# A change to a kernel

A Trainium2 kernel in raw Bass. Each change is traced through the code before it is run; then its result is given, and at the end why.

## The inputs

The reference program's inputs, by name, type and shape:

~~~text
x: float32 [8, 256, 1024]
ctx_4096: float32 [8, 256, 1024]
L0_attn_q_weight: float32 [1024, 1024]
L0_attn_q_scale: float32 [1024]
L0_attn_k_weight: float32 [256, 1024]
L0_attn_k_scale: float32 [256]
L0_attn_v_weight: float32 [256, 1024]
L0_attn_v_scale: float32 [256]
L0_attn_o_weight: float32 [1024, 1024]
L0_attn_o_scale: float32 [1024]
L0_xattn_Wq_d: float32 [1024, 128]
L0_xattn_W_qk: float32 [128, 1024]
L0_xattn_Wkv_d: float32 [1024, 64]
L0_xattn_Wv_u: float32 [64, 1024]
L0_ffn_U1: float32 [1024, 256]
L0_ffn_V1: float32 [256, 5504]
L0_ffn_U2: float32 [2752, 256]
L0_ffn_V2: float32 [256, 1024]
L0_ffn_b1: float32 [5504]
L0_ffn_b2: float32 [1024]
~~~

## The kernel

This version passes the check below. Parts that the changes do not touch are left out, as marked.

~~~python
from contextlib import ExitStack
import concourse.bass as bass
from concourse import mybir
F32 = mybir.dt.float32
F32R = mybir.dt.float32r
F16 = mybir.dt.float16
ALU = mybir.AluOpType
ACT = mybir.ActivationFunctionType
AX = mybir.AxisListType
BATCH, SEQ, D = 8, 256, 1024
P = 128
TOK = BATCH * SEQ
KB = D // P
GT = 512
NG = TOK // GT
TILES = GT // P
GB = GT // SEQ
QT = SEQ // P
HEADS, KV_HEADS = 32, 8
HD = D // HEADS
REP = HEADS // KV_HEADS
KVD = KV_HEADS * HD
XH, XD = 16, 64
XPAIRS = XH // 2
LQ = 128
INTER, RANK = 2752, 256
RB = RANK // P
FB = (INTER + P - 1) // P
# ... lines 29 to 35 stand in the diff
        self.nc, self.ctx = nc, ctx
        self.queue = {e: [] for e in self.ENGINES}
        self.done = {e: ctx.enter_context(nc.semaphore(f"{e}_done")) for e in self.ENGINES[:4]}
        self.count = {e: 0 for e in self.ENGINES}
        self.gate = {e: [] for e in self.ENGINES}
        self.lanes = []
    def op(self, engine, build, waits=(), signal=True):
        waits = self.gate[engine] + list(waits)
# ... lines 44 to 50 left out
    def lane(self, name):
        lane = [self.ctx.enter_context(self.nc.semaphore(name)), 0]
        self.lanes.append(lane)
        return lane
    def dma(self, lane, out, in_, waits=()):
        waits = self.gate["sync"] + list(waits)
        self.gate["sync"] = []
        lane[1] += 16
        self.queue["sync"].append((waits, lambda e: e.dma_start(out, in_), lane[0], 16))
        return (lane[0], lane[1])
    def phase_end(self, apart=()):
        last = [(self.done[e], self.count[e]) for e in self.ENGINES[:4] if self.count[e]]
        last += [(lane[0], lane[1]) for lane in self.lanes if lane[1] and lane not in apart]
        for e in self.ENGINES[1:]:
            self.gate[e] = list(last)
    def emit(self, engine, eng):
        passed = {}
        for waits, build, sem, by in self.queue[engine]:
            for token in waits:
                if token is not None and passed.get(id(token[0]), 0) < token[1]:
                    eng.wait_ge(token[0], token[1])
                    passed[id(token[0])] = token[1]
            ins = build(eng)
            if sem is not None:
# ... lines 75 to 88 stand in the diff
    ctx = ExitStack()
    q = Queues(nc, ctx)
    pe = lambda f, waits=(), signal=False: q.op("tensor", f, waits, signal)
    act = lambda f, waits=(), signal=True: q.op("scalar", f, waits, signal)
    dve = lambda f, waits=(), signal=True: q.op("vector", f, waits, signal)
    pool = lambda f, waits=(), signal=True: q.op("gpsimd", f, waits, signal)
    def sb(name, shape, dt, where=ctx):
        return where.enter_context(nc.sbuf_tensor(name, shape, dt))
    x1 = nc.dram_tensor("x1_scratch", [TOK, D], F32, kind="Internal").ap()
    x2 = nc.dram_tensor("x2_scratch", [TOK, D], F32, kind="Internal").ap()
    rows = lambda a, tile: a[tile * P:(tile + 1) * P, :]
    ident = sb("ident", [P, P], F32)
# ... lines 101 to 104 left out
    xin = Ring(xin_bufs)
    xin_lane = [q.lane(f"xin{i}_loaded") for i in range(3)]
    xres = Ring([sb(f"x_res{i}", [P, D], F32) for i in range(2)])
    xres_lanes = [q.lane(f"x_res{i}_loaded") for i in range(2)]
    store_lanes = [q.lane(f"x_res{i}_stored") for i in range(2)]
# ... lines 110 to 116 left out
    bank = [ctx.enter_context(nc.psum_tensor(f"bank{i}", [P, GT], F32)) for i in range(8)]
# ... lines 118 to 120 left out
    proj = Ring(bank[6:8])
# ... lines 122 to 124 left out
    ident_ok = pool(lambda e: e.tensor_copy(ident16[:, :], ident[:, :]), [c1])
    ones_ok = pool(lambda e: e.memset(ones[:, :], 1.0))
    half_ok = pool(lambda e: e.memset(neg_half[:, :], -0.5))
    def load_rows(src, waits=()):
        buf, users, k = xin.take()
        return buf, k, q.dma(xin_lane[k], buf[:, :], src, list(users) + list(waits))
    def layernorm(buf, k, loaded):
        st, users, sk = bn.take()
        t = [dve(lambda e, i=i: e.bn_stats(st[:, 6 * i:6 * i + 6], buf[:, GT * i:GT * (i + 1)]),
                 [loaded] + users) for i in range(2)]
        t = dve(lambda e: e.bn_aggr(st[:, 12:14], st[:, 0:12]), t)
        dve(lambda e: e.tensor_scalar(st[:, 12:13], st[:, 12:13], -1.0, None, ALU.mult), [t], False)
        t = dve(lambda e: e.tensor_scalar(st[:, 14:15], st[:, 13:14], LN_EPS, None, ALU.add), [t])
        t = pool(lambda e: e.tensor_tensor(st[:, 15:16], st[:, 14:15], neg_half[:, :], ALU.pow), [t, half_ok])
        t = pool(lambda e: e.tensor_scalar(buf[:, :], buf[:, :], st[:, 12:13], st[:, 15:16], ALU.add, ALU.mult), [t])
        bn.used(sk, t)
        return t
    def transpose_tile(src, ready, hi, lo, m, waits, used):
        pieces = []
        for half in range(2):
            def mm(half=half):
# ... lines 146 to 152 left out
                def split():
                    J3 = J[:, :].rearrange("p (k n) -> p k n", k=4)
                    dst = lambda a: a[:, 4 * half:4 * half + 4, m * P:(m + 1) * P]
                    th = act(lambda e: e.activation(dst(hi), J3, ACT.Copy), [t] + waits)
                    tl = dve(lambda e: e.tensor_tensor(dst(lo), J3, as_f32(dst(hi)), ALU.subtract), [th] + waits)
# ... lines 158 to 168 left out
        S, users, sk = scores.take()
# ... lines 170 to 184 left out
    def turn_stage(Pb, pk, te):
        T, users, tk = turned.take()
        for kt in range(QT):
            for qt in range(QT):
                t = pe(lambda e, kt=kt, qt=qt: e.transpose(
                    T[:, kt * SEQ + qt * P:kt * SEQ + (qt + 1) * P],
                    Pb[:, qt * SEQ + kt * P:qt * SEQ + (kt + 1) * P], ident[:, :]),
# ... lines 192 to 200 stand in the diff
        turned.used(tk, t)
        return PT, ptk, t
    AHEAD = 3
    def attention(units, side_work):
        heads = [(u, i) for u in units for i in range(u["heads"])]
        scored, soft, ready, rest = {}, {}, {}, []
        def score(n):
            if n < len(heads):
                u, i = heads[n]
                if i == 0:
                    u.update(u.pop("make")())
                    u["begin"]()
                scored[n] = score_stage(lambda S, w: u["scores"](i, S, w), u["scale"])
        def exp(n):
            if n < len(heads):
                u, i = heads[n]
# ... lines 217 to 219 left out
            score(n)
        exp(0)
        finish = []
        for n in range(len(heads) + 1):
            score(n + AHEAD)
# ... lines 225 to 231 stand in the diff
            for piece in side_work(n):
                r = piece()
                if r:
                    rest.append(r)
            if finish:
                finish.pop(0)()
            if n >= 1:
                u, i = heads[n - 1]
                s = u["set"]
                if i % s == s - 1:
                    u["values"](i // s, [ready.pop(n - s + j) for j in range(s)])
# ... lines 243 to 248 left out
    NSC = (2 * D + 2 * KVD) // P
    QB, VB, OB = KB, KB + KVD // P, KB + 2 * KVD // P
    sc_rows = sb("scale_rows", [NSC, P], F32, mem)
    sc = sb("scale_cols", [P, NSC], F32, mem)
# ... lines 253 to 263 left out
    qst = Ring([sb(f"q_stack{i}", [P, REP, GT], F32R, mem) for i in range(2)])
    OT_hi = sb("attnT_hi", [P, KB, GT], F32R, mem)
    OT_lo = sb("attnT_lo", [P, KB, GT], F32R, mem)
    r_all = sb("recip_all", [P, 4, REP, HD], F32, mem)
    R_sb = sb("recipT", [P, GT], F32, mem)
    OTn = sb("attnT", [P, GT], F32, mem)
    sc_lane = q.lane("scales_loaded")
    st_lanes = [q.lane(f"stack{i}_loaded") for i in range(2)]
    k_lanes = [q.lane(f"k_stack{i}_loaded") for i in range(2)]
    zeroed = []
    t = None
# ... lines 275 to 282 stand in the diff
    def sign_pieces(src, tile, idx, dst, at):
        box = {}
        c = slice(idx, idx + 1)
        def load():
            box["w"], box["k"], box["loaded"] = load_rows(rows(src, tile))
        def mean():
            sg, sgu, box["sk"] = sign_ring.take()
            box["sg"] = sg
            t = act(lambda e: e.activation(sg[:, :], box["w"][:, :], ACT.Abs, accum_out=abs_sum[:, c]),
                    [box["loaded"]] + sgu)
# ... lines 293 to 299 left out
        def mm():
            J, users, jk = proj.take()
# ... lines 302 to 313 left out
        last = None
# ... lines 315 to 333 left out
        loads, norms, turns, shared = [], [], [], {}
# ... lines 335 to 355 left out
    def split_scaled(J, jk, t, idx):
        b, bu, bk = hl.take()
        c = chan[:, idx:idx + 1]
        th = act(lambda e: e.activation(b[:, 0, :], J[:, :], ACT.Copy, scale=c), [t, chan_ok[idx]] + bu)
        tl = dve(lambda e: e.scalar_tensor_tensor(b[:, 1, :], J[:, :], c, b[:, 0, :].bitcast(F32),
# ... lines 361 to 387 left out
    def v_piece(pair):
        def mm():
            J, users, jk = proj.take()
            for i in range(2):
                m = 2 * pair + i
                for kb in range(KB):
                    for part in (hT_hi, hT_lo):
                        last = kb == KB - 1 and part is hT_lo
                        t = pe(lambda e, i=i, m=m, kb=kb, part=part, last=last: e.matmul(
                            J[:, i * KVD:(i + 1) * KVD], part[:, kb, m * P:(m + 1) * P], sW[:, kb, D + KVD:D + 2 * KVD],
                            start=kb == 0 and part is hT_hi, stop=last),
                            hT_ready + users + [signs_ok[VB], signs_ok[VB + 1]], last and i == 1)
            hT_users.append(t)
            def rest():
                cvb = cv[:, :].rearrange("p (o n) -> p o n", o=1).to_broadcast([P, 2, KVD])
                t2 = dve(lambda e: e.tensor_tensor(vall[:, 2 * pair:2 * pair + 2, :],
                                                   J[:, :].rearrange("p (o n) -> p o n", o=2), cvb, ALU.mult),
                         [t, cv_ok[0]] + v_users)
                proj.used(jk, t2)
                v_ready.append(t2)
# ... lines 408 to 414 stand in the diff
                box["J"] = proj.take()
            J, users, jk = box["J"]
            for kb in range(c * KB // n_chunks, (c + 1) * KB // n_chunks):
                for part in (hT_hi, hT_lo):
                    last = kb == KB - 1 and part is hT_lo
                    t = pe(lambda e, kb=kb, part=part, last=last: e.matmul(
                        J[:, :], sW[:, kb, tq * P:(tq + 1) * P], part[:, kb, :],
                        start=kb == 0 and part is hT_hi, stop=last), hT_ready + users + [signs_ok[tq]], last)
            if c < n_chunks - 1:
                return None
            hT_users.append(t)
            def rest():
                b, bk, th, tl = split_scaled(J, jk, t, tq)
                st, su, sk = qst.take()
                lane = st_lanes[sk]
                for part, tok, at in ((0, th, (0, 2)), (1, tl, (1,))):
                    for a in at:
                        for i in range(REP):
                            t2 = q.dma(lane, st[a * HD:(a + 1) * HD, i, :].bitcast(F32),
                                       b[i * HD:(i + 1) * HD, part, :].bitcast(F32), [tok] + su + zeroed)
                hl.used(bk, t2)
                q_ready[g, tq] = (st, sk, t2)
            return rest
        return [lambda c=c: chunk(c) for c in range(n_chunks)]
    OT_ready = {}
    def self_unit(g, tq):
# ... lines 441 to 445 left out
        def mk_scores(i, S, waits):
            b, r = divmod(i, REP)
            st, sk, ready = box["q"]
            for a in range(QT):
                t = pe(lambda e, a=a: e.matmul(S[:, a * SEQ:(a + 1) * SEQ],
                                               st[:, r, b * SEQ + a * P:b * SEQ + (a + 1) * P],
                                               kst[:, tq, b * SEQ:(b + 1) * SEQ], start=True, stop=True),
                       waits + zeroed + [ready, kst_ready[tq // (P // HD)]] + box["su"], a == QT - 1)
# ... lines 454 to 460 left out
        def values(b, pts):
            if b == 0:
                box["O"], box["ou"], box["ok"] = attn.take()
            O = box["O"]
            for kt in range(QT):
                for r in range(REP):
                    PT, ptk, tp = pts[r]
                    t = pe(lambda e, kt=kt, r=r, PT=PT: e.matmul(
                        O[r * HD:(r + 1) * HD, b * SEQ:(b + 1) * SEQ], vall[:, b * QT + kt, tq * HD:(tq + 1) * HD],
                        PT[:, kt * SEQ:(kt + 1) * SEQ], start=kt == 0, stop=kt == QT - 1,
                        tile_position=(0, r * HD)), [tp] + v_ready + box["ou"], kt == QT - 1)
                    if kt == QT - 1:
                        probT.used(ptk, t)
            box["o_t"] = t
        def end():
            s = box["sums"]
            t = dve(lambda e: e.reciprocal(s[:, :, :], s[:, :, :]), [box["exp"]])
            t = pool(lambda e: e.tensor_scalar(
                r_all[:, :, :, :].rearrange("p a r d -> p (a r) d"),
                s[:, :, :].rearrange("p a (r o) -> p (a r) o", o=1).to_broadcast([P, 4 * REP, HD]),
# ... lines 481 to 487 stand in the diff
                t2 = pe(lambda e, a=a: e.transpose(J[:, a * P:(a + 1) * P],
                                                   r_all[:, a, :, :].rearrange("p r d -> p (r d)"), ident[:, :]),
                        [t] + users, a == 3)
            r_users.append(t2)
            t3 = act(lambda e: e.activation(R_sb[:, :], J[:, :], ACT.Copy), [t2] + R_users)
            proj.used(jk, t3)
            t4 = dve(lambda e: e.tensor_tensor(OTn[:, :], box["O"][:, :], R_sb[:, :], ALU.mult),
                     [t3, box["o_t"]] + OTn_users)
            R_users[:] = [t4]
            attn.used(box["ok"], t4)
            t5 = pool(lambda e: e.tensor_scalar(OT_hi[:, tq, :], OTn[:, :], 1.0, 0.0, ALU.mult, ALU.add),
                      [t4] + OT_users)
            t6 = pool(lambda e: e.tensor_tensor(OT_lo[:, tq, :], OTn[:, :], OT_hi[:, tq, :].bitcast(F32),
                                                ALU.subtract), [t5] + OT_users)
            OTn_users[:] = [t6]
            OT_ready[tq] = t6
            if tq == KV_HEADS - 1:
                v_users.clear()
                v_users.append(box["o_t"])
        u.update(begin=begin, scores=mk_scores, sums=sums, values=values, end=end, box=box)
# ... lines 508 to 511 left out
        ready = {}
# ... lines 513 to 548 left out
    x1_stored = {}
    cv_ok, co_ok = [None], [None]
    signs_q = [sign_pieces(wq, i, i, sW, i * P) for i in range(KB)]
# ... lines 552 to 556 left out
    loads, norms, turns = ln_pieces(0)
# ... lines 558 to 567 left out
        for piece in items[k][1] if k < len(items) else ():
            piece()
        for piece in items[k - 1][2] if k else ():
# ... lines 571 to 578 left out
    def kvq_pieces(g):
# ... lines 580 to 586 left out
        return {"k": [k_piece(kt) for kt in range(KVD // P)], "v": [v_piece(i) for i in range(TILES // 2)],
                "q": [whole(q_pieces(g, tq)) for tq in range(2)]}
    new = kvq_pieces(0)
    run(new["k"][0])
    run(new["q"][0])
    cv_ok[0] = scale_all(VB, KVD // P, cv)
    for piece in (new["v"][0], new["v"][1], new["q"][1], new["k"][1]):
        run(piece)
# ... lines 595 to 621 stand in the diff
        o_loads, o_work = o_pieces(g)
        last = KV_HEADS - 1
        plan.setdefault((last, 5), []).append(o_loads[0])
        plan.setdefault((last, 7), []).append(o_loads[1])
        if g + 1 < NG:
            loads, norms, turns = ln_pieces(g + 1)
            for i, piece in ((1, loads[0]), (2, loads[1]), (3, loads[2]), (4, norms[0]), (6, norms[1])):
                plan.setdefault((last, i), []).append(piece)
        late = attention(units, lambda n: plan.get(divmod(n, GB * REP), []))
        if g == 0:
            co_ok[0] = scale_all(OB, KB, co)
        if g + 1 < NG:
# ... lines 634 to 636 left out
            order = [norms[2], turns[0][0], turns[0][1], *late, loads[3], turns[1][0], turns[1][1], o_work[0], turns[2][0],
                     turns[2][1], norms[3], o_work[1], o_loads[2], turns[3][0], turns[3][1], o_work[2], new["k"][0],
# ... lines 639 to 641 left out
            for piece in order:
                run(piece)
        else:
            for f in late:
                f()
            for i, piece in enumerate(o_work):
# ... lines 648 to 658 stand in the diff
    actT = Ring([(sb(f"actT_hi{i}", [P, KB, GT], F32R, mem), sb(f"actT_lo{i}", [P, KB, GT], F32R, mem))
                 for i in range(2)])
    wqd = [sb(f"wq_down_{n}", [P, KB, LQ], F32R, mem) for n in ("hi", "lo")]
    wqk = [sb(f"w_qk_{n}", [P, XH * XD], F32R, mem) for n in ("hi", "lo")]
    wkv = [sb(f"wkv_down_{n}", [P, KB, 2, XD], F32R, mem) for n in ("hi", "lo")]
    wvu = sb("wv_up", [P, XH * XD], F32R, mem)
    cq = sb("cq_hi_lo", [P, 2, GT], F32R, mem)
    ckv = Ring([sb(f"ckv{i}", [P, 2, GT], F32R, mem) for i in range(2)])
    xv = sb("xv_all", [P, TILES, XH * XD], F32, mem)
    hl = Ring([sb(f"xhi_lo{i}", [P, 2, GT], F32R, mem) for i in range(2)])
    xst = Ring([sb(f"xq_stack{i}", [P, 2, GT], F32R, mem) for i in range(3)])
    xg = sb("x_group", [P, TILES, D], F32, mem)
# ... lines 671 to 674 left out
    x2_lanes = [q.lane(f"x2_stored{j}") for j in range(XPAIRS)]
    def split_weight(hi, lo, shape_view, waits):
        th = pool(lambda e: e.tensor_scalar(hi, shape_view, 1.0, 0.0, ALU.mult, ALU.add), waits)
        tl = dve(lambda e: e.tensor_tensor(lo, shape_view, hi.bitcast(F32), ALU.subtract), [th])
        return [th, tl]
    raw_lanes = [q.lane(f"raw_weights{i}_loaded") for i in range(4)]
    raw_qd = xg[:, 0, :].rearrange("p (k n) -> p k n", k=KB)
    raw_kvd = xg[:, 1, 0:KB * XD].rearrange("p (k n) -> p k n", k=KB)
    t_qd = q.dma(raw_lanes[0], raw_qd, wq_d.rearrange("(k p) n -> p k n", p=P))
    t_kvd = q.dma(raw_lanes[1], raw_kvd, wkv_d.rearrange("(k p) n -> p k n", p=P))
# ... lines 685 to 699 stand in the diff
        proj.used(jk, tl)
        return [th, tl]
    def down_three(J, users, w, parts, ready):
        n = 0
        for kb in range(KB):
            for wp, ap in ((0, 0), (0, 1), (1, 0)):
                last = kb == KB - 1 and wp == 1
                t = pe(lambda e, kb=kb, wk=w(wp, kb), ap=ap, first=n == 0, last=last: e.matmul(
                    J[:, :], wk, parts[ap][:, kb, :], start=first, stop=last), ready + users, last)
                n += 1
        return t
    def turned_group(g, src, waits, normed):
        state, loads, norms, turns = {"ready": []}, [], [], []
        for m in range(TILES):
            def load(m=m):
                state[m] = load_rows(rows(src, g * TILES + m), waits)
            def norm(m=m):
                if normed:
                    buf, k, loaded = state[m]
# ... lines 719 to 733 left out
    x2_stored = []
    cols = lambda a, g, j: a[g * GT:(g + 1) * GT, j * P:(j + 1) * P].rearrange("(a p) n -> p a n", p=P)
    xg_loaded, xg_reload = {}, []
    def cross_unit(g, j, kv, kvk, kv_ok, v_ok, stacks, n_heads=2 * GB):
        box = {}
        st, sk, ready = stacks[j]
        def begin():
            box["sums"], box["su"], box["sk"] = row_sums.take()
        def mk_scores(i, S, waits):
            b, r = divmod(i, 2)
            for a in range(QT):
                for part in range(2):
                    t = pe(lambda e, a=a, part=part: e.matmul(
                        S[:, a * SEQ:(a + 1) * SEQ], st[:, r, b * SEQ + a * P:b * SEQ + (a + 1) * P],
                        kv[:, part, b * SEQ:(b + 1) * SEQ], start=part == 0, stop=part == 1),
                        waits + [ready] + kv_ok + box["su"], a == QT - 1 and part == 1)
# ... lines 750 to 757 left out
        def values(b, pts):
            if b == 0:
                box["O"], box["ou"], box["ok"] = attn.take()
            O = box["O"]
            for kt in range(QT):
                for r in range(2):
                    PT, ptk, tp = pts[r]
                    t = pe(lambda e, kt=kt, r=r, PT=PT: e.matmul(
                        O[r * XD:(r + 1) * XD, b * SEQ:(b + 1) * SEQ],
                        xv[:, b * QT + kt, (2 * j + r) * XD:(2 * j + r + 1) * XD],
                        PT[:, kt * SEQ:(kt + 1) * SEQ], start=kt == 0, stop=kt == QT - 1,
                        tile_position=(0, r * XD)), [tp] + v_ok + box["ou"], kt == QT - 1)
                    if kt == QT - 1:
                        probT.used(ptk, t)
            box["o_t"] = t
            if j == XPAIRS - 1:
                xv_users[:] = [t]
# ... lines 775 to 784 left out
        def finish(tr, rc, rk):
            o, ok = box["copy"]
            t = box["copied"]
            J, users, jk = proj.take()
            for a in range(TILES):
                t2 = pe(lambda e, a=a: e.transpose(J[:, a * P:(a + 1) * P], o[:, a * P:(a + 1) * P], ident[:, :]),
                        [t] + users, a == TILES - 1)
            OTs.used(ok, t2)
            y, yu, yk = tmp.take()
            heads4 = lambda a: a.rearrange("p (a r d) -> p a r d", a=TILES, r=2)
            t3 = dve(lambda e: e.tensor_tensor(
                heads4(y[:, :]), heads4(J[:, :]),
                rc[:, :, :].rearrange("p a (r o) -> p a r o", o=1).to_broadcast([P, TILES, 2, XD]), ALU.mult),
                [t2, tr] + yu)
            proj.used(jk, t3)
            xr.used(rk, t3)
            xs = xg[:, :, j * P:(j + 1) * P]
            t4 = pool(lambda e: e.tensor_tensor(xs, xs, y[:, :].rearrange("p (a n) -> p a n", a=TILES), ALU.add),
                      [t3, xg_loaded[j]])
            tmp.used(yk, t4)
            stored = q.dma(x2_lanes[j], cols(x2, g, j), xs, [t4])
            x2_stored.append(stored)
            for again in xg_reload:
                again()
            xg_reload.clear()
            if g + 1 < NG:
                def again():
                    xg_loaded[j] = q.dma(xg_lanes[j], xs, cols(x1, g + 1, j), [stored])
                xg_reload.append(again)
        return dict(heads=n_heads, scale=XD ** -0.5, set=2, box=box, begin=begin, scores=mk_scores, sums=sums,
                    values=values, end=end)
    def low_rank(state, w, waits):
        J, users, jk = proj.take()
        t = down_three(J, users, w, state["parts"], state["ready"] + waits)
        actT.used(state["k"], t)
        return lambda hi, lo, hl_users: split_bank(J, jk, t, hi, lo, hl_users)
    def v_up(kv, kv_ok, m, n):
        J, users, jk = proj.take()
# ... lines 823 to 829 stand in the diff
        else:
            t = dve(lambda e: e.tensor_copy(dst, J[:, :]), [t] + xv_users)
        proj.used(jk, t)
        return t
    def xq_piece(j, stacks, cq_ok):
        def mm():
            J, users, jk = proj.take()
            for n, (wp, ap) in enumerate(((0, 0), (0, 1), (1, 0))):
                t = pe(lambda e, wp=wp, ap=ap, n=n: e.matmul(
                    J[:, :], wqk[wp][:, j * P:(j + 1) * P], cq[:, ap, :], start=n == 0, stop=n == 2),
# ... lines 840 to 842 left out
            def rest():
                b, bu, bk = hl.take()
                th, tl = split_bank(J, jk, t, b[:, 0, :], b[:, 1, :], bu)
                st, su, sk = xst.take()
                for part, tok in ((0, th), (1, tl)):
                    for r in range(2):
                        t2 = q.dma(xst_lanes[sk], st[part * XD:(part + 1) * XD, r, :].bitcast(F32),
# ... lines 850 to 854 left out
    def group_inputs(g):
        xs, *x_work = turned_group(g, x1, list(x1_stored.values()), True)
        cs, *c_work = turned_group(g, ctx_in, [], False)
        return xs, cs, *[a + b for a, b in zip(x_work, c_work)]
    xs, cs, loads, norms, turns = group_inputs(0)
    for m in range(3):
        xs[m] = cross_first[m]
    for i in range(2 * TILES):
        run(turns[2 * i])
        run(turns[2 * i + 1])
        if i + 3 < 2 * TILES:
# ... lines 866 to 877 stand in the diff
            cq_split = low_rank(xs, lambda wp, kb: wqd[wp][:, kb, :], wqd_ok)
        ckv_split = low_rank(cs, lambda wp, kb: wkv[wp][:, kb, :, :].rearrange("p c n -> p (c n)"), wkv_ok)
        if g:
            cq_ok = cq_split(cq[:, 0, :], cq[:, 1, :], cq_users)
        kv, ku, kvk = ckv.take()
        kv_ok = ckv_split(kv[:, 0, :], kv[:, 1, :], ku)
        for f in late:
            f()
        if g == 0:
            nxt = group_inputs(1)
            for i in range(3):
                nxt[2][i]()
        stacks = {}
        for j in range(2):
            run(xq_piece(j, stacks, cq_ok))
        v_ok = [v_up(kv, kv_ok, m, n) for m in range(TILES) for n in range(2)]
        plan = {}
        for j in range(XPAIRS):
            if j + 2 < XPAIRS:
                plan[j, 1] = [xq_piece(j + 2, stacks, cq_ok)]
# ... lines 898 to 912 stand in the diff
            for j in range(3):
                def ffn_load(j=j):
                    ffn_first.append(load_rows(rows(x2, j), stored))
                def ffn_norm(j=j):
                    buf, k, loaded = ffn_first[j]
                    ffn_first[j] = buf, k, layernorm(buf, k, loaded)
                plan.setdefault((4 + j, 0), []).append(ffn_load)
                plan.setdefault((5 + j, 0), []).append(ffn_norm)
        late = attention(units, lambda n: plan.get(divmod(n, 2 * GB), []))
# ... lines 922 to 927 left out
    actT = Ring([[sb(f"hT3_{n}", [P, KB, GT], F32R, mem) for n in ("hi", "lo")]])
    u1s = [sb(f"u1_{n}", [P, KB, RANK], F32R, mem) for n in ("hi", "lo")]
    v2s = [sb(f"v2_{n}", [P, RB, D], F32R, mem) for n in ("hi", "lo")]
    v1_all = sb("v1_all", [P, RB, 2, INTER], F32, mem)
    u2_all = sb("u2_all", [P, FB, RANK], F32, mem)
    v1s = Ring([[sb(f"v1_{n}{i}", [P, 2, RB, P], F32R, mem) for n in ("hi", "lo")] for i in range(2)])
    u2s = Ring([[sb(f"u2_{n}{i}", [P, RB, P], F32R, mem) for n in ("hi", "lo")] for i in range(3)])
    pT = Ring([[sb(f"pT{i}_{n}", [P, RB, GT], F32R, mem) for n in ("hi", "lo")] for i in range(2)])
    inner = Ring([sb(f"inner{i}", [P, GT], F32, mem) for i in range(2)])
    inner_hl = Ring([sb(f"inner_hl{i}", [P, 2, GT], F32R, mem) for i in range(2)])
    zT = [sb(f"zT_{n}", [P, RB, GT], F32R, mem) for n in ("hi", "lo")]
    b1_rows = sb("b1_rows", [2 * FB, P], F32, mem)
    b1c = sb("b1_cols", [P, 2 * FB], F32, mem)
    b2_all = sb("b2_all", [P, D], F32, mem)
    b1_lane, b2_lane = q.lane("b1_loaded"), q.lane("b2_loaded")
    CB = 4
    w_lanes = [q.lane(f"inner_weights{i}_loaded") for i in range((FB + CB - 1) // CB)]
    def in_group(g):
        state, loads, norms, turns = turned_group(g, x2, x2_stored[g * XPAIRS:(g + 1) * XPAIRS], True)
        box = {"state": state}
        def down(r, c, n_chunks):
# ... lines 949 to 953 left out
            J, users, jk = box["J"]
            for kb in range(c * KB // n_chunks, (c + 1) * KB // n_chunks):
                for n, (wp, ap) in enumerate(PASSES):
                    last = kb == KB - 1 and n == 2
                    t = pe(lambda e, kb=kb, wp=wp, ap=ap, first=kb == 0 and n == 0, last=last: e.matmul(
                        J[:, :], u1s[wp][:, kb, r * P:(r + 1) * P], state["parts"][ap][:, kb, :], start=first,
                        stop=last), state["ready"] + u1_ok + users, last)
            if c < n_chunks - 1:
                return None
            if r == RB - 1:
                actT.used(state["k"], t)
            parts = box["p"]
            return lambda: box["ok"].extend(split_bank(J, jk, t, parts[0][:, r, :], parts[1][:, r, :], box["pu"]))
        return box, loads, norms, turns, [lambda r=r, c=c: down(r, c, 2) for r in range(RB) for c in range(2)]
    PASSES = ((0, 0), (0, 1), (1, 0))
    box, loads, norms, turns, downs = in_group(0)
# ... lines 970 to 993 stand in the diff
            t = q.dma(w_lanes[c], v1_all[:, :, half, c0:c1],
                      v1[:, half * INTER + c0:half * INTER + c1].rearrange("(r p) n -> p r n", p=P))
        f1 = c1 // P
        t = q.dma(w_lanes[c], u2_all[:, c * CB:f1, :], u2[c0:f1 * P, :].rearrange("(f p) n -> p f n", p=P))
        if f1 * P < c1:
            t = q.dma(w_lanes[c], u2_all[0:FLAST, FB - 1, :], u2[f1 * P:c1, :], [u2_zero])
# ... lines 1000 to 1022 stand in the diff
        (hi, lo), su, sk = v1s.take()
        ready = [w_loaded[f // CB]] + su
        n = P if f < FB - 1 else FLAST
# ... lines 1026 to 1032 stand in the diff
        ok = split_weight(zh[:, :, :], zl[:, :, :], u2f, [w_loaded[f // CB]] + zu)
        return (hi, lo), sk, [th, tl], (zh, zl), zk, ok
    def gate_up_stage(f, w, wk_, w_ok, parts, p_ok):
        banks = []
        for s in range(2):
            G, gu, gk = gate_up.take()
            for r in range(RB):
                for n, (wp, ap) in enumerate(PASSES):
                    last = r == RB - 1 and n == 2
                    t = pe(lambda e, G=G, s=s, r=r, n=n, wp=wp, ap=ap, last=last: e.matmul(
# ... lines 1043 to 1048 left out
        t = act(lambda e: e.activation(a[:, :], G[:, :], ACT.Silu, bias=b1c[:, f:f + 1]), [tg, b1_ok] + au)
        gate_up.used(gk, t)
        t = dve(lambda e: e.scalar_tensor_tensor(a[:, :], U[:, :], b1c[:, FB + f:FB + f + 1], a[:, :],
                                                 ALU.add, ALU.mult), [t, tu])
        gate_up.used(uk, t)
        b, bu, bk = inner_hl.take()
        th = act(lambda e: e.activation(b[:, 0, :], a[:, :], ACT.Copy), [t] + bu)
        tl = dve(lambda e: e.tensor_tensor(b[:, 1, :], a[:, :], b[:, 0, :].bitcast(F32), ALU.subtract), [th] + bu)
# ... lines 1057 to 1062 stand in the diff
                t = pe(lambda e, r=r, n=n, wp=wp, ap=ap: e.matmul(
                    z_banks[r][:, :], w[wp][:, r, :], b[:, ap, :], start=f == 0 and n == 0,
                    stop=f == FB - 1 and n == 2, skip_group_check=True), b_ok + w_ok + z_users,
                    r == RB - 1 and n == 2)
        inner_hl.used(bk, t)
        u2s.used(wk_, t)
        return t
    def z_split(t):
        ok = []
        for r in range(RB):
            hi, lo = (a[:, r, :] for a in zT)
            th = act(lambda e, r=r, hi=hi: e.activation(hi, z_banks[r][:, :], ACT.Copy), [t] + zT_users)
            tl = dve(lambda e, r=r, hi=hi, lo=lo: e.tensor_tensor(lo, z_banks[r][:, :], hi.bitcast(F32),
                                                                  ALU.subtract), [th] + zT_users)
            ok += [th, tl]
        z_users[:] = ok
        return ok
# ... lines 1080 to 1087 stand in the diff
            J, users, jk = proj.take()
            for r in range(RB):
                for i, (wp, ap) in enumerate(PASSES):
                    last = r == RB - 1 and i == 2
                    t = pe(lambda e, r=r, i=i, wp=wp, ap=ap, last=last: e.matmul(
                        J[:, :], zT[ap][:, r, m * P:(m + 1) * P], v2s[wp][:, r, n * GT:(n + 1) * GT],
                        start=r == 0 and i == 0, stop=last), state["z"] + v2_ok + users, last)
            zT_users[:] = [t]
            def rest():
                xs = buf[:, n * GT:(n + 1) * GT]
                t2 = dve(lambda e: e.tensor_tensor(xs, xs, b2_all[:, n * GT:(n + 1) * GT], ALU.add), [loaded, b2_ok])
# ... lines 1099 to 1105 stand in the diff
            pieces += [lambda m=m, n=n: piece(m, n) for n in range(2)]
        return state, loads, pieces
    weights = {0: inner_weights(0)}
    out_state = {}
    out_loads, out_pieces = [], []
    for g in range(NG):
        p_ok, parts, pk = box["ok"], box["p"], box["pk"]
        plan = {f: [] for f in range(FB)}
        for i, piece in enumerate(out_pieces):
            plan[i + 1].append(piece)
            if i in (1, 3):
                plan[i + 2].append(out_loads[i // 2 + 2])
        if g + 1 < NG:
            box, loads, norms, turns, downs = in_group(g + 1)
            for i, f in enumerate((5, 6, 7, 11)):
                plan[f].append(loads[i])
                plan[f + 1].append(norms[i])
            for i, piece in enumerate(turns):
                plan[i + 9].append(piece)
# ... lines 1125 to 1132 stand in the diff
            inner_parts, t_gu = gate_up_stage(f, v, vk, v_ok, parts, p_ok)
            if f + 1 < FB or g + 1 < NG:
                weights[(f + 1) % FB] = inner_weights((f + 1) % FB)
            rests = [piece() for piece in plan[f]]
            if pending:
                z_stage(*pending)
            pending = (f, *inner_parts, *z_weights)
            for r in rests:
                if r:
# ... lines 1142 to 1151 stand in the diff
    with nc.Block() as block:
        @block.sync
        def _(eng):
            q.emit("sync", eng)
            for sem, value in ends:
                eng.wait_ge(sem, value)
        @block.tensor
        def _(eng):
            q.emit("tensor", eng)
        @block.scalar
        def _(eng):
            q.emit("scalar", eng)
        @block.vector
        def _(eng):
            q.emit("vector", eng)
        @block.gpsimd
        def _(eng):
# ... lines 1169 to 1190 left out
~~~

## The check

Each version is built for the chip and then run in the instruction-level simulator with its race detector on. The run must end, and the outputs must be finite and agree with the reference within bounds. A version can fail by a data race, a semaphore race, a deadlock, NaN or inf, wrong values, a read of memory that it has not written, or a refusal by the build. The simulator fills memory that was never written with NaN and refuses most reads of bytes that still belong to an earlier tile.

## Change 1, to the kernel above

~~~diff
--- before.py
+++ after.py
@@ -29,7 +29,7 @@
 FLAST = INTER - (FB - 1) * P
 LN_EPS = 1e-5
 SIGN_EPS = 1e-8
-ON_SCALAR = (1, 4, 6)
+ON_SCALAR_SELF, ON_SCALAR_CROSS = (1, 4, 6), (1, 3, 5, 7)
 class Queues:
     ENGINES = ("tensor", "scalar", "vector", "gpsimd", "sync")
     def __init__(self, nc, ctx):
@@ -75,14 +75,18 @@
                 ins.then_inc(sem, by)
 class Ring:
     def __init__(self, bufs):
-        self.bufs, self.users, self.n = bufs, [[] for _ in bufs], -1
+        self.bufs, self.users, self.n, self.held = bufs, [[] for _ in bufs], -1, set()
     def take(self):
         self.n += 1
+        while self.n % len(self.bufs) in self.held:
+            self.n += 1
+            assert len(self.held) < len(self.bufs), "every buffer is held: the last user was not named"
         k = self.n % len(self.bufs)
-        assert self.n < len(self.bufs) or self.users[k], "taken before its last user was named"
+        self.held.add(k)
         users, self.users[k] = self.users[k], []
         return self.bufs[k], users, k
     def used(self, k, *tokens):
+        self.held.discard(k)
         self.users[k] += tokens
 def build_program(nc, x, ctx_in, wq, qs, wk, ks, wv, vs, wo, os_, wq_d, w_qk, wkv_d, wv_u,
                   u1, v1, u2, v2, b1, b2, out):
@@ -192,9 +196,9 @@
                     te + users, signal=kt == QT - 1 and qt == QT - 1)
         prob.used(pk, t)
         return T, tk, t
-    def evac_stage(T, tk, t, n):
+    def evac_stage(T, tk, t, n, on_scalar):
         PT, ptu, ptk = probT.take()
-        if n % 8 in ON_SCALAR:
+        if n % 8 in on_scalar:
             t = act(lambda e: e.activation(PT[:, :], T[:, :], ACT.Copy), [t] + ptu)
         else:
             t = dve(lambda e: e.tensor_copy(PT[:, :], T[:, :]), [t] + ptu)
@@ -225,7 +229,7 @@
             if n < len(heads):
                 T = turn_stage(*soft.pop(n))
                 exp(n + 1)
-                ready[n] = evac_stage(*T, n)
+                ready[n] = evac_stage(*T, n, heads[n][0]["on_scalar"])
             for r in rest:
                 r()
             rest = []
@@ -275,8 +279,8 @@
     for src, n, at in ((qs, KB, 0), (ks, KVD // P, QB), (vs, KVD // P, VB), (os_, KB, OB)):
         t = q.dma(sc_lane, sc_rows[at:at + n, :], src.rearrange("(a b) -> a b", b=P))
     J, users, jk = proj.take()
-    t = pe(lambda e: e.transpose(J[:, 0:NSC], sc_rows[:, :], ident[0:NSC, 0:NSC]), [t, ident_ok], True)
-    sc_ok = dve(lambda e: e.tensor_copy(sc[:, :], J[:, 0:NSC]), [t])
+    t = pe(lambda e, J=J: e.transpose(J[:, 0:NSC], sc_rows[:, :], ident[0:NSC, 0:NSC]), [t, ident_ok], True)
+    sc_ok = dve(lambda e, J=J: e.tensor_copy(sc[:, :], J[:, 0:NSC]), [t])
     proj.used(jk, sc_ok)
     chan_ok = {}
     signs_ok = {}
@@ -408,7 +412,8 @@
             return rest
         return mm
     q_ready = {}
-    def q_pieces(g, tq, n_chunks=4):
+    Q_CHUNKS = KB
+    def q_pieces(g, tq, n_chunks=Q_CHUNKS):
         box = {}
         def chunk(c):
             if c == 0:
@@ -481,7 +486,7 @@
                 1.0, 0.0, ALU.mult, ALU.add), [t] + r_users)
             r_users.clear()
             row_sums.used(box["sk"], t)
-            return [lambda: finish(t)]
+            return [lambda: None, lambda: finish(t)]
         def finish(t):
             J, users, jk = proj.take()
             for a in range(4):
@@ -595,27 +600,28 @@
     cross_first = []
     o_loads, o_left = [], []
     for g in range(NG):
-        units = [{"heads": GB * REP, "make": lambda tq=tq, g=g: self_unit(g, tq)} for tq in range(KV_HEADS)]
+        units = [{"heads": GB * REP, "on_scalar": ON_SCALAR_SELF, "make": lambda tq=tq, g=g: self_unit(g, tq)} for tq in range(KV_HEADS)]
         queries = {}
         plan = {}
         if o_left:
             plan[0, 0], plan[0, 1] = [o_left[0]], [o_left[1]]
         for u in range(KV_HEADS - 2):
-            for i in range(4):
+            for i in range(Q_CHUNKS):
                 def chunk(u=u, i=i, g=g, queries=queries):
                     if i == 0:
                         queries[u] = q_pieces(g, u + 2)
                     return queries[u][i]()
-                plan.setdefault((u, i + 2), []).append(chunk)
+                at = max(0, u * GB * REP + 6 - Q_CHUNKS + i)
+                plan.setdefault(divmod(at, GB * REP), []).append(chunk)
         if g == 0:
             for u in range(KV_HEADS):
-                at_o = (4, 5, 7) if u + 1 < KV_HEADS else (1, 2, 4)
+                at_o = (3, 4, 7) if u + 1 < KV_HEADS else (1, 2, 4)
                 for piece, i in zip(signs_o[u][1:], at_o):
                     plan.setdefault((u, i), []).append(piece)
                 if u + 1 < KV_HEADS:
                     plan.setdefault((u, 5), []).append(signs_o[u + 1][0])
                 if u + 3 < KB:
-                    for piece, i in zip(signs_q[u + 3][1:], (1, 2, 4)):
+                    for piece, i in zip(signs_q[u + 3][1:], (0, 1, 4)):
                         plan.setdefault((u, i), []).append(piece)
                 if u + 4 < KB:
                     plan.setdefault((u, 4), []).append(signs_q[u + 4][0])
@@ -648,11 +654,11 @@
                 run(piece)
                 if i in (1, 3):
                     o_loads[i // 2 + 2]()
-                if i in (2, 3, 4):
-                    cross_first.append(load_rows(rows(x1, i - 2), [x1_stored[i - 2]]))
-                if i in (5, 6, 7):
-                    buf, k, loaded = cross_first[i - 5]
-                    cross_first[i - 5] = buf, k, layernorm(buf, k, loaded)
+                if i < 3:
+                    cross_first.append(load_rows(rows(x1, i), [x1_stored[i]]))
+                if 3 <= i < 6:
+                    buf, k, loaded = cross_first[i - 3]
+                    cross_first[i - 3] = buf, k, layernorm(buf, k, loaded)
     q.phase_end(apart=store_lanes)
     mem.close()
     mem = ExitStack()
@@ -685,15 +691,18 @@
     t_qk = q.dma(raw_lanes[2], xg[:, 2, :], w_qk)
     q.dma(raw_lanes[3], xg[0:XD, 3, :], wv_u)
     t_vu = q.dma(raw_lanes[3], xg[XD:P, 3, :], wv_u)
-    wqd_ok = split_weight(wqd[0][:, :, :], wqd[1][:, :, :], raw_qd, [t_qd])
-    wkv_ok = []
-    for c in range(2):
-        wkv_ok += split_weight(wkv[0][:, :, c, :], wkv[1][:, :, c, :], raw_kvd, [t_kvd])
-    wqk_ok = split_weight(wqk[0][:, :], wqk[1][:, :], xg[:, 2, :], [t_qk])
-    t = pool(lambda e: e.tensor_scalar(wvu[:, :], xg[:, 3, :], 1.0, 0.0, ALU.mult, ALU.add), [t_vu])
-    wvu_ok = dve(lambda e: e.tensor_tensor(wvu[XD:P, :], xg[XD:P, 3, :], wvu[XD:P, :].bitcast(F32),
-                                           ALU.subtract), [t])
-    raw_free = wqd_ok + wkv_ok + wqk_ok + [wvu_ok]
+    wqd_ok, wkv_ok, wqk_ok, wvu_ok = [], [], [], []
+    def split_wqd():
+        wqd_ok.extend(split_weight(wqd[0][:, :, :], wqd[1][:, :, :], raw_qd, [t_qd]))
+    def split_wkv():
+        for c in range(2):
+            wkv_ok.extend(split_weight(wkv[0][:, :, c, :], wkv[1][:, :, c, :], raw_kvd, [t_kvd]))
+    def split_wqk():
+        wqk_ok.extend(split_weight(wqk[0][:, :], wqk[1][:, :], xg[:, 2, :], [t_qk]))
+    def split_wvu():
+        t = pool(lambda e: e.tensor_scalar(wvu[:, :], xg[:, 3, :], 1.0, 0.0, ALU.mult, ALU.add), [t_vu])
+        wvu_ok.append(dve(lambda e: e.tensor_tensor(wvu[XD:P, :], xg[XD:P, 3, :], wvu[XD:P, :].bitcast(F32),
+                                                    ALU.subtract), [t]))
     def split_bank(J, jk, t, hi, lo, waits):
         th = act(lambda e: e.activation(hi, J[:, :], ACT.Copy), [t] + waits)
         tl = dve(lambda e: e.tensor_tensor(lo, J[:, :], hi.bitcast(F32), ALU.subtract), [th] + waits)
@@ -823,7 +832,7 @@
         for part in range(2):
             t = pe(lambda e, part=part: e.matmul(
                 J[:, :], kv[:, part, m * P:(m + 1) * P], wvu[:, n * GT:(n + 1) * GT],
-                start=part == 0, stop=part == 1), kv_ok + [wvu_ok] + users, part == 1)
+                start=part == 0, stop=part == 1), kv_ok + wvu_ok + users, part == 1)
         dst = xv[:, m, n * GT:(n + 1) * GT]
         if n:
             t = act(lambda e: e.activation(dst, J[:, :], ACT.Copy), [t] + xv_users)
@@ -866,12 +875,14 @@
             loads[i + 3]()
         if i + 2 == 3:
             norms[3]()
+        if i < 4:
+            (split_wqd, split_wkv, split_wqk, split_wvu)[i]()
         if i == TILES:
             cq_split = low_rank(xs, lambda wp, kb: wqd[wp][:, kb, :], wqd_ok)
             cq_ok = cq_split(cq[:, 0, :], cq[:, 1, :], cq_users)
     for j in range(XPAIRS):
         xg_loaded[j] = q.dma(xg_lanes[j], xg[:, :, j * P:(j + 1) * P], cols(x1, 0, j),
-                             raw_free + list(x1_stored.values()))
+                             wqd_ok + wkv_ok + wqk_ok + wvu_ok + list(x1_stored.values()))
     late, ffn_first = [], []
     for g in range(NG):
         if g:
@@ -898,15 +909,15 @@
             if g + 1 < NG:
                 xs, cs, loads, norms, turns = nxt
                 plan[j, 0] = [turns[2 * j]]
-                plan[j, 2] = [norms[j + 1]] if j + 1 < len(norms) else []
+                plan[j, 0] += [norms[j + 1]] if j + 1 < len(norms) else []
                 plan[j, 3] = [turns[2 * j + 1]] + ([loads[j + 3]] if j + 3 < len(loads) else [])
         if g + 1 < NG:
-            plan[0, 0].insert(0, norms[0])
+            nxt[3][0]()
         if g + 2 < NG:
             nxt = group_inputs(g + 2)
             for j in range(3):
                 plan[5 + j, 3].append(nxt[2][j])
-        units = [{"heads": 2 * GB, "make": lambda j=j: cross_unit(g, j, kv, kvk, kv_ok, v_ok, stacks)}
+        units = [{"heads": 2 * GB, "on_scalar": ON_SCALAR_CROSS, "make": lambda j=j: cross_unit(g, j, kv, kvk, kv_ok, v_ok, stacks)}
                  for j in range(XPAIRS)]
         if g + 1 == NG:
             stored = x2_stored[0:XPAIRS]
@@ -970,24 +981,18 @@
     first_state = box["state"]
     for m in range(3):
         first_state[m] = ffn_first[m]
-    t = pool(lambda e: e.memset(b1_rows[:, :], 0.0))
-    for i in range(2):
-        q.dma(b1_lane, b1_rows[i * FB:i * FB + FB - 1, :],
-              b1[i * INTER:i * INTER + (FB - 1) * P].rearrange("(a b) -> a b", b=P), [t])
-        t2 = q.dma(b1_lane, b1_rows[i * FB + FB - 1:i * FB + FB, 0:FLAST],
-                   b1[i * INTER + (FB - 1) * P:(i + 1) * INTER].rearrange("(a b) -> a b", a=1), [t])
-    J, users, jk = proj.take()
-    t = pe(lambda e, J=J: e.transpose(J[:, 0:2 * FB], b1_rows[:, :], ident[0:2 * FB, 0:2 * FB]), [t2] + users, True)
-    b1_ok = dve(lambda e, J=J: e.tensor_copy(b1c[:, :], J[:, 0:2 * FB]), [t])
-    proj.used(jk, b1_ok)
     u1_ok, v2_ok = [], []
+    u1_raw = []
     for i in range(2):
         buf, users, k = xres.take()
         b3 = buf[:, :].rearrange("p (k n) -> p k n", k=4)
         t = q.dma(xres_lanes[k], b3, u1[i * 4 * P:(i + 1) * 4 * P, :].rearrange("(k p) n -> p k n", p=P), users)
+        u1_raw.append((b3, k, t))
+    def split_u1(i):
+        b3, k, t = u1_raw[i]
         ok = split_weight(u1s[0][:, 4 * i:4 * i + 4, :], u1s[1][:, 4 * i:4 * i + 4, :], b3, [t])
         xres.used(k, *ok)
-        u1_ok += ok
+        u1_ok.extend(ok)
     def load_inner_weights(c):
         c0, c1 = c * CB * P, min(INTER, (c + 1) * CB * P)
         for half in range(2):
@@ -1000,23 +1005,34 @@
         return t
     u2_zero = pool(lambda e: e.memset(u2_all[:, FB - 1, :], 0.0))
     w_loaded = {0: load_inner_weights(0)}
+    t = pool(lambda e: e.memset(b1_rows[:, :], 0.0))
+    for i in range(2):
+        q.dma(b1_lane, b1_rows[i * FB:i * FB + FB - 1, :],
+              b1[i * INTER:i * INTER + (FB - 1) * P].rearrange("(a b) -> a b", b=P), [t])
+        t2 = q.dma(b1_lane, b1_rows[i * FB + FB - 1:i * FB + FB, 0:FLAST],
+                   b1[i * INTER + (FB - 1) * P:(i + 1) * INTER].rearrange("(a b) -> a b", a=1), [t])
+    w_loaded[1] = load_inner_weights(1)
     for i in range(2 * TILES):
         run(turns[i])
         if i == 1:
             loads[3]()
         if i == 3:
             norms[3]()
+        if i in (1, 3):
+            split_u1((i - 1) // 2)
+    J, users, jk = proj.take()
+    t = pe(lambda e, J=J: e.transpose(J[:, 0:2 * FB], b1_rows[:, :], ident[0:2 * FB, 0:2 * FB]), [t2] + users, True)
+    b1_ok = dve(lambda e, J=J: e.tensor_copy(b1c[:, :], J[:, 0:2 * FB]), [t])
+    proj.used(jk, b1_ok)
     for p in downs:
         run(p)
-    for c in range(1, len(w_lanes)):
-        w_loaded[c] = load_inner_weights(c)
-    for i in range(RB):
+    b2_ok = q.dma(b2_lane, b2_all[:, :], b2.rearrange("(o n) -> o n", o=1).to_broadcast([P, D]))
+    def load_v2(i):
         buf, users, k = xres.take()
         t = q.dma(xres_lanes[k], buf[:, :], rows(v2, i), users)
         ok = split_weight(v2s[0][:, i, :], v2s[1][:, i, :], buf[:, :], [t])
         xres.used(k, *ok)
-        v2_ok += ok
-    b2_ok = q.dma(b2_lane, b2_all[:, :], b2.rearrange("(o n) -> o n", o=1).to_broadcast([P, D]))
+        v2_ok.extend(ok)
     gate_up = Ring(bank[0:4])
     z_banks = [bank[4], bank[5]]
     def inner_weights(f):
@@ -1026,7 +1042,7 @@
         if n < P:
             ready = [pool(lambda e, a=a: e.memset(a[:, :, :, :].bitcast(F32), 0.0), su) for a in (hi, lo)] + ready
         gu = v1_all[:, :, :, f * P:f * P + n].rearrange("p r s n -> p s r n")
-        th = pool(lambda e: e.tensor_scalar(hi[:, :, :, 0:n], gu, 1.0, 0.0, ALU.mult, ALU.add), ready)
+        th = act(lambda e: e.activation(hi[:, :, :, 0:n], gu, ACT.Copy), ready)
         tl = pool(lambda e: e.tensor_tensor(lo[:, :, :, 0:n], gu, hi[:, :, :, 0:n].bitcast(F32), ALU.subtract), [th])
         (zh, zl), zu, zk = u2s.take()
         u2f = u2_all[:, f, :].rearrange("p (r n) -> p r n", r=RB)
@@ -1057,6 +1073,7 @@
         inner.used(ak, tl)
         return (b, bk, [th, tl]), tu
     z_users, zT_users = [], []
+    last_lanes = [q.lane(f"last_out_stored{m}") for m in range(TILES)]
     def z_stage(f, b, bk, b_ok, w, wk_, w_ok):
         for r in range(RB):
             for n, (wp, ap) in enumerate(PASSES):
@@ -1080,8 +1097,9 @@
     def out_group(g):
         state, loads, pieces = {}, [], []
         def load(m):
-            buf, users, k = xres.take()
-            t = q.dma(xres_lanes[k], buf[:, :], rows(x2, g * TILES + m), users + x2_stored[g * XPAIRS:(g + 1) * XPAIRS])
+            ring, lanes = (xin, xin_lane) if g == NG - 1 and m >= 2 else (xres, xres_lanes)
+            buf, users, k = ring.take()
+            t = q.dma(lanes[k], buf[:, :], rows(x2, g * TILES + m), users + x2_stored[g * XPAIRS:(g + 1) * XPAIRS])
             state[m] = buf, k, t
         def piece(m, n):
             buf, k, loaded = state[m]
@@ -1099,7 +1117,10 @@
                 t2 = dve(lambda e: e.tensor_tensor(xs, J[:, :], xs, ALU.add), [t, t2])
                 proj.used(jk, t2)
                 if n == 1:
-                    xres.used(k, q.dma(store_lanes[k], rows(out, g * TILES + m), buf[:, :], [t2]))
+                    if g == NG - 1:
+                        q.dma(last_lanes[m], rows(out, g * TILES + m), buf[:, :], [t2])
+                    else:
+                        xres.used(k, q.dma(store_lanes[k], rows(out, g * TILES + m), buf[:, :], [t2]))
             return rest
         for m in range(TILES):
             loads.append(lambda m=m: load(m))
@@ -1125,8 +1146,17 @@
             for i, piece in enumerate(downs):
                 plan[i + 17].append(piece)
         out_state, out_loads, out_pieces = out_group(g)
+        if g == 0:
+            for c in range(2, len(w_lanes)):
+                def more(c=c):
+                    w_loaded[c] = load_inner_weights(c)
+                plan[CB * (c - 2)].insert(0, more)
+            for i in range(RB):
+                plan[3 + CB * i].append(lambda i=i: load_v2(i))
         plan[FB - 2].append(out_loads[0])
         plan[FB - 1].append(out_loads[1])
+        if g == NG - 1:
+            plan[FB - 1] += out_loads[2:]
         pending = None
         for f in range(FB):
             v, vk, v_ok, *z_weights = weights.pop(f)
@@ -1142,10 +1172,8 @@
                     r()
         pT.used(pk, t_gu)
         out_state["z"] = z_split(z_stage(*pending))
-    for i, piece in enumerate(out_pieces):
+    for piece in out_pieces:
         run(piece)
-        if i in (1, 3):
-            out_loads[i // 2 + 2]()
     q.phase_end()
     ends = list(q.gate["sync"])
     mem.close()
~~~

### Trace

1. Inventory in diff order.
 - `ON_SCALAR` splits in two: evacuation engine per unit kind.
 - `Ring`: `held` set, skipping, new assert; touches every ring.
 - `J=J` on the scale transpose: PSUM bank 6.
 - `Q_CHUNKS = KB` = 8: a `proj` bank held longer.
 - `end` returns a leading no-op: `finish` one step later.
 - Self plan: chunk and sign slots.
 - `cross_first` loads and norms earlier (`xin`, `x1`).
 - Cross weight splits moved into the turn loop; lists replace `raw_free`.
 - Norms in the cross plan earlier.
 - Phase 3: b1, u1, v2 and inner weight loads moved; `th` of v1 on ScalarE.
 - `last_lanes`; last rows 2, 3 in `xin`.

2. Ring. Each queue keeps Python order, and every token comes from an op built earlier. `dma` adds 16 and returns the new total. The waits-for graph therefore only points backward, provided the builder's asserts hold. `take` fires its assert only when all buffers are held. A buffer never taken has no users; a released one carries its users. The live question is whether any ring runs out, chiefly `proj` with banks 6 and 7.

3. Scale transpose. `J=J` binds bank 6 when the op is built, in both the PE write and the VectorE read, and `proj.used(jk, sc_ok)` names that same slot. The later `J, users, jk = proj.take()` in the same function no longer changes it.

4. Chunks. `at = max(0, 8u - 2 + i)`. u=0: steps 0,0,0,1,2,3,4,5. u=1: 6 to 13. u=5: 38 to 45, that is (4,6) to (5,5). The last chunk's `rest` runs in step 8u+6, before chunk 0 of u+1 takes a bank there. One `proj` bank is thus held nearly always, leaving one. With `kb` range c..c+1, start is at c=0 and stop at c=7, all into one bank.

5. Does the remaining bank suffice? `signs_q` mm is at (u,4), its rest by 5. `signs_o` mm is at (u,7), its rest by (u+1,0). `end` is queued after the pop at step 8(u+1); step +1 pops the no-op, step +2 pops `finish`. At (u+1,2) no side piece takes `proj` besides the q chunk, and `finish` frees its bank at once. For g>0, `o_left[0]` at (0,0) shares with the chunk; its rest frees the bank at (0,1) before `o_left[1]`, whose rest runs at (0,2). Last unit: sign mm at (7,4), finish at (7,2), no chunk. The printed part of sign mm shows one take, and the old plan already ran it at (u,4) with q holding the other bank. The body of the o piece is left out.

6. Are the signs ready for the earlier chunk? Unit u's chunk 0 at (u-1,6) looks up `signs_ok[u+2]`. `signs_q[u+2]` is mm'd at (u-1,4), with its rest at (u-1,5), so the key exists. For u=0 index 2 must come from setup, as before, since the plan only adds 3 upward. Sign pieces stay in order: load (u-1,4), then 0, 1, 4; for o load (u-1,5), then 3, 4, 7.

7. q stack reuse: the `qst.take` still happens at step 8u+6, as with four chunks. Scores for unit u's last head are built at step 8u+4. Delayed `finish`: the next unit's `values(0)` takes `attn` at step 8(u+1)+4, after `attn.used` at +2. The next `end` collects `r_users` at +8. `late` now has the no-op and finish, both run before `o_work[0]`. Closed.

8. Last self group: loads at i=0,1,2 wait for `x1_stored[i]`, tiles of group 0 stored groups earlier; norms at 3,4,5 find their entry. `xin` has three buffers and no `ln_pieces` then.

9. Cross splits: i=0..3 fill the four lists. `low_rank(xs, ..., wqd_ok)` runs at i=4, after the fill. `kv_ok + wvu_ok` concatenates lists. The `xg` reload waits on all four lists, built after the loop, so raw weights are not overwritten early. Could a list be copied while empty? The printed readers all follow the loop.

10. Cross norms: `norms[0]` runs before `nxt` is rebound, and its load was issued the round before. `norms[j+1]` at (j,0): for j=2, `norms[3]` at (2,0), `loads[3]` at (0,3). `turns[2j]` at (j,0) uses `norms[j]` from (j-1,0). Last is `norms[7]` at (6,0), `loads[7]` at (4,3).

11. Phase 3 start. `split_u1(0)` at i=1 and (1) at i=3; `downs` read `u1_ok` afterwards. b1: memset, four DMAs each wait `[t]`, and `t2` carries 64, the lane's total; the transpose waits for 64. `t2` is not reassigned between, because `load_inner_weights` and pieces have their own locals.

12. Inner weights: `w_lanes` has 6. Chunks 0 and 1 are early; 2,3,4,5 go at f=0,4,8,12. First lookups: `inner_weights(8)` at f=7, 12 at 11, 16 at 15, 20 at 19. All present. v2 at f=3 and f=7; first reader is `out_pieces` in g=1. `xres` is free in g=0 until f=20. Closed.

13. `th` on ScalarE: `ready` has `w_loaded`, the `v1s` users and for f=21 both Pool memsets. SBUF fp32 in, F32R out through Copy is the form already used for `hi` splits. `tl` on Pool waits `[th]`, which itself waited for everything in `ready`, so `lo`'s earlier readers and the load precede it. PE waits `[th, tl]`. Is the ScalarE op gated against phase-2 memory? `phase_end` puts a gate on scalar's first op, and this comes later.

14. Last group: at f=20 and 21, rows 0, 1 take `xres`, freed since group 2's last piece at plan[8]; rows 2, 3 take `xin`, whose last turns were in g=2. Users carry those reads. Nothing retakes them, so never calling `used` is harmless. `last_lanes` are in `self.lanes`, so the final `phase_end` puts them in `ends`. The loads' list is run before any final piece. How `xin_bufs` is allocated is left out; turns in this phase already use that ring.

15. Space and semaphores: no buffer is added; four semaphores join some tens, under the 256 on the core that the Trainium skill's overview gives, of which some are reserved. Evacuation only changes engine, with waits `[t] + ptu`.

16. Weighing: no fault follows from printed lines. The riskiest change is the `proj` bank held nearly always; the rests, run before each step's side pieces, and the slots of step 5 keep it within two banks. The riskiest new access is the ScalarE write of `v1`'s hi tile, closed by its `ready` list. Forecast: it should pass, with residual risk in unprinted o pieces and ring sizes.

Verdict before the run: it passes the check (chance of passing: 85 in 100).

### Result

The version passed the check.

## Why change 1 passed

A near version failed with a data race:

~~~text
PsumBankConflict: PSUM bank conflict (core 0): PE WRITE(bank7) and the earlier DVE READ(bank7) both use PSUM bank 7, partitions 0-31, and nothing orders them: the earlier instruction is DVE instruction #1 and engine PE is only synchronized with DVE instructions through #0.
Prior Instruction I-13640 : DVE TensorCopy wait:S[tensor_done]>=1 out=[dt.float32@scale_cols_set:[[20, 128], [1, 20]]] in=[dt.float32@bank7_set:[[512, 128], [1, 20]]]  update:S[vector_done]++1
[cut]
~~~

From that version to this one:

~~~diff
--- before.py
+++ after.py
@@ -280,6 +280,6 @@
         t = q.dma(sc_lane, sc_rows[at:at + n, :], src.rearrange("(a b) -> a b", b=P))
     J, users, jk = proj.take()
-    t = pe(lambda e: e.transpose(J[:, 0:NSC], sc_rows[:, :], ident[0:NSC, 0:NSC]), [t, ident_ok], True)
-    sc_ok = dve(lambda e: e.tensor_copy(sc[:, :], J[:, 0:NSC]), [t])
+    t = pe(lambda e, J=J: e.transpose(J[:, 0:NSC], sc_rows[:, :], ident[0:NSC, 0:NSC]), [t, ident_ok], True)
+    sc_ok = dve(lambda e, J=J: e.tensor_copy(sc[:, :], J[:, 0:NSC]), [t])
     proj.used(jk, sc_ok)
     chan_ok = {}
~~~

The weak place is the scale transpose. `proj = Ring(bank[6:8])` starts at `n` = -1, so this first take gives bank 6, and `proj.used(jk, sc_ok)` files the reader under that slot. The lambdas run only in `emit`, after `build_program` has rebound its own `J` at the b1 take. `lambda e, J=J:` fixes bank 6 when the op is queued.

Without the defaults, both lambdas use the last `J`. The near run shows it: the DVE TensorCopy into `scale_cols` reads bank7, although `sc_ok` sits with bank 6. The next fresh take gives bank 7 with empty `users`, so the PE write there waits for nothing from that copy, and PE knows DVE only "through #0". The semaphore order between transpose and copy stays intact; only the slot's bookkeeping is wrong.

The old lambdas also stand in the passing kernel. Likely they were safe there because the b1 take landed on bank 6. This change moves that take behind the turns and alters how `Ring` advances; the full count of takes is not printed.

The deciding rule is Python's late binding, from the code; the message confirms it. For such an unordered pair on a chip (not run), the Trainium skill's PSUM page requires different engines to be ordered per bank and quadrant.

The trace in hindsight. The forecast was right. Step 3 decided it: it names bank 6, binds it in both the PE write and the VectorE read, and sees that the later take "no longer changes it". It does not say that the slot's parity could shift under this change.

Two side remarks are false, without effect on the verdict. Step 9 says that the printed readers all follow the loop, but `low_rank(xs, ..., wqd_ok)` reads `wqd_ok` inside it at i=4; that is safe because `split_wqd` filled the list at i=0. Step 10 says that the load for `norms[0]` was issued the round before, but in g=0 `nxt[2][i]()` issues it in the same round, before the norm. Recounted: chunks at 8u-2+i; four b1 DMAs give 64; six `w_lanes`, with `inner_weights(8)`, 12, 16 and 20 looked up at f=7, 11, 15 and 19; `norms[7]` at (6,0).

Step 5 rested on unprinted o and sign bodies, step 6 on setup for index 2, step 14 on `xin_bufs`. The result settles the doubt about exhausted rings, since every take passed the assert, and finds no race on the `v1` hi tile in the simulator.

To carry over. When a change moves a ring take or alters how a ring advances, check every queued lambda whose variable is rebound later in the same function: a late-bound buffer can stop matching the slot that `used` names.
